# A change to a kernel

A Trainium2 kernel in Tile. Each change is traced through the code before it is run; then its result is given, and at the end why.

## The inputs

From the reference program:

~~~python
kernel_name = 'mk_recurrent_d2_jaxref_r8_d990b6'
~~~

The reference program's inputs, by name, type and shape:

~~~text
L0_attn_x: float32 [8, 1024, 128]
L0_attn_time_mix_k: float32 [1, 1, 128]
L0_attn_time_mix_v: float32 [1, 1, 128]
L0_attn_time_mix_r: float32 [1, 1, 128]
L0_attn_time_decay: float32 [16, 8]
L0_attn_time_first: float32 [16, 8]
L0_attn_Wk: float32 [128, 128]
L0_attn_Wv: float32 [128, 128]
L0_attn_Wr: float32 [128, 128]
L0_attn_Wo: float32 [128, 128]
L0_attn_ln_g: float32 [128]
L0_attn_ln_b: float32 [128]
L0_ffn_w_gate: float32 [352, 128]
L0_ffn_w_up: float32 [352, 128]
L0_ffn_w_down: float32 [128, 352]
L1_attn_Wq: float32 [1024, 128]
L1_attn_Wk: float32 [1024, 128]
L1_attn_Wv: float32 [1024, 128]
L1_attn_wq_conv: float32 [1024, 1, 4]
L1_attn_wk_conv: float32 [1024, 1, 4]
L1_attn_wv_conv: float32 [1024, 1, 4]
L1_attn_Wfa: float32 [128, 128]
L1_attn_Wfb: float32 [1024, 128]
L1_attn_Wb: float32 [8, 128]
L1_attn_Wga: float32 [128, 128]
L1_attn_Wgb: float32 [1024, 128]
L1_attn_A_log: float32 [8]
L1_attn_dt_bias: float32 [8, 128]
L1_attn_o_norm_w: float32 [128]
L1_attn_Wo: float32 [128, 1024]
L1_ffn_W1: float32 [4, 128, 512]
L1_ffn_b1: float32 [4, 512]
L1_ffn_W2: float32 [4, 512, 128]
L1_ffn_b2: float32 [4, 128]
L1_ffn_Wg: float32 [128, 4]
L1_ffn_bg: float32 [4]
~~~

## The kernel

This version passes the check below. Parts that the changes do not touch are left out, as marked.

~~~python
# ... lines 1 to 3 stand in the diff
from concourse import mybir
from concourse._compat import with_exitstack
F32 = mybir.dt.float32
I32 = mybir.dt.int32
AF = mybir.ActivationFunctionType
ALU = mybir.AluOpType
AX = mybir.AxisListType
PSUM = bass.MemoryType.PSUM
DRAM = bass.MemoryType.DRAM
P = 128
NBP = 4
NC4 = 4
H = 8
LN_EPS = 1e-5
FI = 352
FCH = ((0, 128), (128, 128), (256, 96))
# ... lines 20 to 23 left out
    def t(self, pool, shape, tag, dt=F32):
        return pool.tile(shape, dt, name=tag, tag=tag)
def make_ident(nc, ident):
    nc.gpsimd.memset(ident, 0.0)
    nc.gpsimd.affine_select(out=ident, in_=ident, pattern=[[-1, P]], compare_op=ALU.not_equal,
                            fill=1.0, base=0, channel_multiplier=1)
def rsqrt(k, pool, v, n, tag):
# ... lines 31 to 34 left out
    nc.vector.tensor_scalar(out=y.bitcast(I32), in0=y.bitcast(I32), scalar1=-1, scalar2=0x5F3759DF, op0=ALU.mult, op1=ALU.add)
    for _ in range(3):
        nc.gpsimd.tensor_tensor(out=t, in0=y, in1=y, op=ALU.mult)
        nc.gpsimd.tensor_tensor(out=t, in0=t, in1=v, op=ALU.mult)
        nc.gpsimd.tensor_scalar(out=t, in0=t, scalar1=-0.5, scalar2=1.5, op0=ALU.mult, op1=ALU.add)
# ... lines 40 to 60 left out
def load_weights(k, I, cst, c0, tmp, ps):
    nc = k.nc
    k.ident = k.t(cst, [P, P], "ident")
    make_ident(nc, k.ident)
    ld = nc.sync.dma_start
    def w(name, shape, src=None, eng=None, pool=None):
        a = k.t(pool or cst, shape, name)
        (eng or nc.sync).dma_start(out=a, in_=src if src is not None else I[name])
# ... lines 69 to 83 left out
    wo = w("wo0T", [P, P], pool=c0)
# ... lines 85 to 88 left out
    pb = k.t(ps, [P, 512], "g")
    nc.tensor.matmul(pb[:, :P], lhsT=bbc, rhs=wo, start=True, stop=True)
    k.bo0 = k.t(c0, [P, P], "bo0")
    nc.scalar.copy(k.bo0, pb[:, :P])
    nc.vector.tensor_scalar(out=wo, in0=wo, scalar1=lngb[:, 0:1], scalar2=None, op0=ALU.mult)
    pm = k.t(ps, [P, 512], "g")
    nc.tensor.matmul(pm[:, :P], lhsT=ones, rhs=wo, start=True, stop=True)
    k.wo0 = k.t(c0, [P, P], "wo0")
    nc.vector.tensor_tensor(out=k.wo0, in0=wo, in1=pm[:, :P], op=ALU.subtract)
    k.wgq = k.t(c0, [P, 2, FI], "wgq")
    for i, nm in enumerate(("wgate", "wup")):
        for o, n in FCH:
# ... lines 101 to 104 left out
            nc.tensor.transpose(pt[:, :n], r, k.ident[:n, :n])
            nc.scalar.copy(k.wgq[:, i, o:o + n], pt[:, :n])
# ... lines 107 to 110 left out
    for i, (o, n) in enumerate(FCH):
        pt = k.t(ps, [P, 512], "g")
        nc.tensor.transpose(pt[:n, :P], r[:, o:o + n], k.ident)
        nc.scalar.copy(k.wdq[:n, i, :], pt[:n, :P])
    k.cw = w("conv", [P, 2, H, 4])
    k.wfa = w("wfaT", [P, P])
    k.wfb = w("wfbT", [P, 1024])
    k.wb = w("wbT", [P, H])
    k.wga = w("wgaT", [P, P])
    al = w("alog", [P, H], I["alog"].to_broadcast([P, H]))
    k.negA = k.t(cst, [P, H], "negA")
    nc.scalar.activation(out=k.negA, in_=al, func=AF.Exp)
    nc.vector.tensor_scalar(out=k.negA, in0=k.negA, scalar1=-1.0, scalar2=None, op0=ALU.mult)
    k.dt = w("dt", [P, H])
    k.onw = w("onw", [P, 1])
    k.b1 = w("b1", [P, 4, 4])
# ... lines 127 to 138 left out
def layer0(k, I, D, ctx):
    tc, nc = k.tc, k.nc
    wk = ctx.enter_context(tc.tile_pool(name="p1", bufs=2))
    st1 = ctx.enter_context(tc.tile_pool(name="p1s", bufs=2))
    ps = ctx.enter_context(tc.tile_pool(name="ps1", bufs=8, space=PSUM))
# ... lines 144 to 147 left out
    G = lambda: k.t(ps, [P, 512], "g")
    for bp in range(NBP):
        prev = None
        for c in range(NC4):
            g = bp * 4 + c
            xg = k.t(wk, [P, 4, P], "xg")
            for b in range(2):
                nc.sync.dma_start(out=xg[:, 2 * b:2 * b + 2, :],
                                  in_=I["x"][2 * bp + b, 256 * c:256 * c + 256, :].rearrange("(j t) c -> t j c", t=P))
# ... lines 157 to 162 left out
            pt = G()
            for j in range(4):
                nc.tensor.transpose(pt[:, P * j:P * j + P], xn[:, j, :], k.ident)
            nc.scalar.copy(xnT[:, :, 1:257], pt.rearrange("p (b t) -> p b t", b=2))
            pr = []
            for i in range(3):
                q = G()
# ... lines 170 to 172 left out
                pr.append(q)
            kk = k.t(wk, [P, 512], "k0")
            nc.scalar.copy(kk, pr[0])
            kv = k.t(wk, [P, 512], "kv0")
            nc.vector.tensor_tensor(out=kv, in0=pr[1], in1=kk, op=ALU.mult)
            sc = k.t(wk, [P, 2, 256], "scan")
            for b in range(2):
                nc.vector.tensor_tensor_scan(
                    out=sc[:, b, :], data0=k.decay, data1=kv[:, 256 * b:256 * b + 256],
                    initial=0.0 if c == 0 else prev["scan"][:, b, 255:256], op0=ALU.mult, op1=ALU.add)
            o = k.t(wk, [P, 512], "o0")
            nc.vector.scalar_tensor_tensor(out=kv, in0=kv, scalar=k.tf[:, 0:1], in1=sc.rearrange("p b t -> p (b t)"),
                                           op0=ALU.mult, op1=ALU.add)
            nc.vector.tensor_tensor(out=o, in0=kv, in1=pr[2], op=ALU.mult)
            prev = {"xnT": xnT, "scan": sc}
            po = G()
            for j in range(4):
                nc.tensor.transpose(po[:, P * j:P * j + P], o[:, P * j:P * j + P], k.ident)
            mv = stats(k, st1, [po[:, P * j:P * j + P] for j in range(4)], "lno")
            vo = k.t(st1, [P, 4], "vo")
            nc.vector.tensor_scalar(out=vo, in0=mv[:, :, 1], scalar1=LN_EPS, scalar2=None, op0=ALU.add)
            rs = rsqrt(k, st1, vo, 4, "rso")
            pw = G()
            s = k.t(wk, [P, 4, P], "s0")
            for j in range(4):
                nc.tensor.matmul(pw[:, P * j:P * j + P], lhsT=o[:, P * j:P * j + P], rhs=k.wo0, start=True, stop=True)
                nc.vector.scalar_tensor_tensor(out=s[:, j, :], in0=pw[:, P * j:P * j + P], scalar=rs[:, j:j + 1],
                                               in1=k.bo0, op0=ALU.mult, op1=ALU.add)
            xq = k.t(wk, [P, 512], "xq")
            quant(k, wk, xn.rearrange("p j c -> p (j c)"), xq, 32, "qx")
            px = G()
            for j in range(4):
                nc.tensor.transpose(px[:, P * j:P * j + P], xq[:, P * j:P * j + P], k.ident)
            xqT = k.t(wk, [P, 512], "xqT")
            nc.scalar.copy(xqT, px)
            h = k.t(wk, [P, 4, FI], "h0")
            for j in range(4):
                pg, pu = G(), G()
# ... lines 211 to 216 left out
            hT = k.t(wk, [P, 4, 3, P], "hT")
            for j in range(4):
                ph = G()
                for i, (f, n) in enumerate(FCH):
                    nc.tensor.transpose(ph[:n, P * i:P * i + P], h[:, j, f:f + n], k.ident)
                nc.scalar.copy(hT[:, j, 0:2, :], ph[:, 0:256].rearrange("p (i t) -> p i t", i=2))
                nc.scalar.copy(hT[:96, j, 2, :], ph[:96, 256:384])
            pd = G()
            for j in range(4):
                for i, (f, n) in enumerate(FCH):
                    nc.tensor.matmul(pd[:, P * j:P * j + P], lhsT=hT[:n, j, i, :], rhs=k.wdq[:n, i, :],
# ... lines 228 to 232 left out
            x2 = k.t(wk, [P, 4, P], "x2")
            nc.vector.tensor_tensor(out=x2.rearrange("p j c -> p (j c)"), in0=gg,
                                    in1=xg.rearrange("p j c -> p (j c)"), op=ALU.add)
            nc.sync.dma_start(out=D["x2"][g], in_=x2)
            xn2 = layernorm(k, st1, wk, x2, "ln2")
            pt = G()
            for j in range(4):
                nc.tensor.transpose(pt[:, P * j:P * j + P], xn2[:, j, :], k.ident)
            xp = k.t(wk, [P, 2, 256], "xp1")
            nc.scalar.copy(xp.rearrange("p b t -> p (b t)"), pt)
            nc.sync.dma_start(out=D["xTp"][:, 2 * bp:2 * bp + 2, 3 + 256 * c:3 + 256 * c + 256], in_=xp)
def stats(k, pool, srcs, tag):
    nc = k.nc
    n = len(srcs)
    st = k.t(pool, [P, n, 6], tag + "_st")
    mv = k.t(pool, [P, n, 2], tag + "_mv")
    for j, s in enumerate(srcs):
        nc.vector.bn_stats(out=st[:, j, :], in_=s)
        nc.vector.bn_aggr(out=mv[:, j, :], in_=st[:, j, :])
    return mv
def layernorm(k, pool, wk, x, tag):
    nc = k.nc
    mv = stats(k, pool, [x[:, j, :] for j in range(4)], tag)
    v = k.t(pool, [P, 4], tag + "_v")
    nc.vector.tensor_scalar(out=v, in0=mv[:, :, 1], scalar1=LN_EPS, scalar2=None, op0=ALU.add)
    rs = rsqrt(k, pool, v, 4, tag)
    xn = k.t(wk, [P, 4, P], tag + "_xn")
    for j in range(4):
        nc.vector.tensor_scalar(out=xn[:, j, :], in0=x[:, j, :], scalar1=mv[:, j, 0:1], scalar2=rs[:, j:j + 1],
                                op0=ALU.subtract, op1=ALU.mult)
# ... lines 263 to 268 stand in the diff
        tc, nc = k.tc, k.nc
        E = ctx.enter_context
        pool = lambda name, bufs, **kw: E(tc.tile_pool(name=name, bufs=bufs, **kw))
        self.sb = pool("sb", 1)
        self.pj = pool("pj", 1, space=PSUM)
        self.lv = pool("lv", 1, space=PSUM)
        self.ep = pool("ep", 1, space=PSUM)
        self.gp = pool("gp", 2, space=PSUM)
# ... lines 277 to 291 stand in the diff
    def G(self):
        return self.k.t(self.gp, [P, 512], "g")
    def E(self):
        return self.k.t(self.ep, [P, 512], "e")
    def Q(self):
        return self.k.t(self.st, [P, 512], "q")
    def tab(self, inst):
        if self.last is not None:
            self.k.tc.add_manual_dep(inst.ins, self.last.name,
                                     mybir.DependencyInfo(mybir.DependencyClass.NoSync, mybir.DependencyReason.DATA),
# ... lines 302 to 361 stand in the diff
        return xp[:, j // 2, o:o + P]
    def conv(self, B, i):
        k, nc = self.k, self.k.nc
        V = nc.vector
# ... lines 366 to 371 stand in the diff
                q = 1 - n
                pp = k.t(self.pj, [P, 2, 512], "pj")
                for b in range(2):
                    nc.tensor.matmul(pp[:, b, :259], lhsT=w2[:, q, P * hl:P * hl + P], rhs=B["xp"][:, b, 0:259], start=True, stop=True)
                yt = self.t([P, 512], "y", 4)
                y = yt.rearrange("p (b t) -> p b t", b=2)
                w = k.cw[:, q, 2 * i + hl, :]
                nc.scalar.activation(out=y, in_=pp[:, :, 3:259], func=AF.Copy, scale=w[:, 3:4])
# ... lines 380 to 429 stand in the diff
            cs = slice(512 * hl, 512 * hl + 512)
            pz = self.E()
            nc.tensor.matmul(pz, lhsT=k.wfb[:, P * h:P * h + P], rhs=B["fa"], start=True, stop=True)
# ... lines 433 to 457 stand in the diff
            self.tab(nc.scalar.activation(out=a[:, cs], in_=r["sp"][:, cs], func=AF.Exp, scale=k.negA[:, h:h + 1]))
    def levels(self, B, i):
        k, nc = self.k, self.k.nc
        V = nc.vector
        r = B["pairs"][i]
        F, tot = r["F"], r["a"]
        M = self.t([P, 8, 162], "M")
        KB = self.t([P, 1024], "KB")
        A = self.t([P, 8, 96], "A")
        V.tensor_tensor(out=KB, in0=F[:, 0].rearrange("p h t -> p (h t)"), in1=tot, op=ALU.mult)
        Fm = F.rearrange("p i h t -> p i (h t)")
        for l in range(7):
            hh = 1 << l
            if l % 2 == 0:
                la = k.t(self.lv, [P, 512], "lv")
            for u in range(8):
                o = la[:, 256 * (l % 2) + 32 * u:256 * (l % 2) + 32 * u + 32]
                if l < 5:
                    for qd in range(4):
                        cs = slice(P * u + 32 * qd, P * u + 32 * qd + 32)
                        rh = Fm[:, :, cs].rearrange("p i (n s t) -> p i n s t", s=2, t=hh)[:, :, :, 1, :]
                        nc.tensor.matmul(o[32 * qd:32 * qd + 32].rearrange("p (i n t) -> p i n t", i=2, t=hh),
                                         lhsT=KB[:, cs], rhs=rh, start=True, stop=True, tile_position=(0, 32 * qd))
                else:
                    if l == 6:
                        o = la[:, 64 * u:64 * u + 64]
                    for b in range(0, P, 2 * hh):
                        L = slice(P * u + b, P * u + b + hh)
                        R = slice(P * u + b + hh, P * u + b + 2 * hh)
                        nc.tensor.matmul(o[b:b + hh], lhsT=KB[:, L], rhs=Fm[:, 1, R], start=True, stop=True,
                                         tile_position=(0, b))
                        nc.tensor.matmul(o[b + hh:b + 2 * hh], lhsT=Fm[:, 0, R], rhs=KB[:, L], start=True, stop=True,
                                         tile_position=(0, b + hh))
            nb = 512 // hh
            tl, tr = tot[:, 0:2 * nb:2], tot[:, 1:2 * nb:2]
            Fr = Fm.rearrange("p i (n s t) -> p i n s t", s=2, t=hh)[:, :, :, 1, :]
# ... lines 494 to 500 stand in the diff
                lv = la.rearrange("p (l u i e) -> p i l u e", l=2, u=8, i=2)
                for q in range(2):
                    o = 81 * q + 16 * (l - 1)
                    if l < 5:
                        nc.scalar.copy(M[:, :, o:o + 32].rearrange("p u (l e) -> p l u e", l=2), lv[:, q])
                    else:
                        nc.scalar.copy(M[:, :, o:o + 16], lv[:, q, 0])
            if l == 5:
# ... lines 509 to 514 stand in the diff
        kb = self.t([P, 8, P], "kbw")
        for hl in range(2):
            pk = k.t(self.lv, [P, 512], "lv")
# ... lines 518 to 523 stand in the diff
        M = B["pairs"][i]["M"]
# ... lines 525 to 533 stand in the diff
        U, vb = self.U, self.vb
        w = self.t([P, 32], "w")
        wn = self.t([P, 32], "wn")
        vb3 = vb.rearrange("p (a b) -> p a b", a=32)
        def fill(q):
            for half in range(2):
                pk = self.t([P, 16 * 81], "pk")
                nc.sync.dma_start(out=pk.rearrange("p (s e) -> p s e", s=16), in_=dM[:, 16 * half:16 * half + 16, 81 * q:81 * q + 81])
                o = 16 * half
                if q == 0:
                    nc.scalar.copy(w[:, o:o + 16], pk[:, 80:16 * 81:81])
                    nc.scalar.mul(wn[:, o:o + 16], w[:, o:o + 16], -1.0)
                else:
                    nc.scalar.copy(U[:, 33 * o:33 * o + 16 * 33 - 32:33], pk[:, 80:16 * 81:81])
                for l in range(5 - half):
                    hh = 1 << l
                    nb = max(8 // hh, 1)
                    src = view(pk, 16 * l + (8 if half else 0), [[2 * hh * 81 + hh, nb], [81, hh], [1, hh]])
                    dst = view(U, 33 * o + hh, [[2 * hh * 32 + 2 * hh, nb], [32, hh], [1, hh]])
                    if q == 0:
                        V.tensor_tensor(out=dst, in0=src, in1=view(wn, o, [[2 * hh, nb], [1, hh], [0, hh]]), op=ALU.mult)
# ... lines 555 to 566 stand in the diff
            for z in range(32 // (2 * n)):
                o = z * 2 * n * 33
                for t0 in range(0, n, hn):
                    for i0 in range(0, n, min(n, 1024 // (hn * (t0 + hn)))):
                        ni = min(n, 1024 // (hn * (t0 + hn)))
                        nk = t0 + hn
                        tmp = self.t([P, 1024], "tmp")
                        tv = tmp[:, :ni * hn * nk].rearrange("p (i t k) -> p i t k", t=hn, k=nk)
# ... lines 575 to 580 stand in the diff
                    for t0 in range(0, n, nt):
                        tmp = self.t([P, 1024], "tmp")
                        tv = tmp[:, :hn * nt * nk].rearrange("p (i t k) -> p i t k", t=nt, k=nk)
# ... lines 584 to 589 stand in the diff
        nc.scalar.copy(vt.rearrange("p (b a) -> p a b", a=32), va.rearrange("p (a b) -> p a b", a=32))
        fill(1)
        for nm, src in (("dV", va), ("dT", vt), ("dA", U)):
            B[nm] = k.t(self.dr, [4, 8, 4, 32, 32], nm)
            nc.sync.dma_start(out=B[nm].rearrange("i u q s t -> (i u q) (s t)"), in_=src)
# ... lines 595 to 605 stand in the diff
        for b in (0, 64):
            nc.sync.dma_start(out=af[b:b + 32, :, b + 32:b + 64], in_=B["dB"][i, b:b + 32, :, 0:32])
        for qd in range(4):
            rows = slice(32 * qd, 32 * qd + 32)
            nc.sync.dma_start(out=vf[rows, :, rows], in_=B["dV"][i, :, qd].rearrange("u s t -> s u t"))
            nc.sync.dma_start(out=af[rows, :, rows], in_=B["dA"][i, :, qd].rearrange("u s t -> s u t"))
# ... lines 612 to 617 stand in the diff
            L, R = slice(b, b + 32), slice(b + 32, b + 64)
            for u in range(8):
# ... lines 620 to 637 stand in the diff
        for u in range(8):
# ... lines 639 to 644 stand in the diff
                             tile_position=(0, 0))
        nc.scalar.copy(vf[L, :, R], pf[L].rearrange("p (u t) -> p u t", u=8))
    def values(self, B, i):
# ... lines 648 to 653 stand in the diff
            for b in range(2):
# ... lines 655 to 705 stand in the diff
            ga = B["ga"] = self.t([P, 512], "ga")
# ... lines 707 to 712 stand in the diff
        for c in range(2):
            pg = self.G()
            for b in range(2):
# ... lines 716 to 721 stand in the diff
        for pg in r["pg"]:
# ... lines 723 to 745 stand in the diff
            for b in range(2):
                for hl in range(2):
                    cs = slice(P * (2 * b + hl), P * (2 * b + hl) + P)
                    n = 4 * hl + 2 * b + c
# ... lines 750 to 769 stand in the diff
        pl = self.E()
        for j in range(4):
            nc.tensor.matmul(pl[:, 4 * j:4 * j + 4], lhsT=self.tok(xp, j), rhs=k.wg, start=True, stop=True)
# ... lines 773 to 778 stand in the diff
        V.tensor_tensor(out=oh, in0=lg, in1=mx.unsqueeze(2).to_broadcast([P, 4, 4]), op=ALU.is_equal)
        free = self.t([P, 4], "free")
        V.tensor_scalar(out=free, in0=oh[:, :, 0], scalar1=-1.0, scalar2=1.0, op0=ALU.mult, op1=ALU.add)
        for e in range(1, 4):
# ... lines 783 to 794 stand in the diff
        nc.scalar.copy(acc, pb)
# ... lines 796 to 833 stand in the diff
            nc.sync.dma_start(out=self.out[2 * bp + b, 256 * c:256 * c + 256, :].rearrange("(j t) c -> t j c", t=P),
                              in_=acc[:, 256 * b:256 * b + 256].rearrange("p (j c) -> p j c", j=2))
@with_exitstack
def tile_recurrent_d2(ctx, tc, I, out, debug=None):
    k = K(tc)
    E = ctx.enter_context
    cst = E(tc.tile_pool(name="cst", bufs=1))
    dr = E(tc.tile_pool(name="dr", bufs=1, space=DRAM))
    D = {"x2": k.t(dr, [16, P, 4, P], "dx2"), "wv": k.t(dr, [4, P, 4, 256], "dwv"), "xTp": k.t(dr, [P, 8, 1028], "dxTp")}
    with ExitStack() as c1:
        c0 = c1.enter_context(tc.tile_pool(name="c0", bufs=1))
        with tc.tile_pool(name="tmp", bufs=2) as tmp, tc.tile_pool(name="ps0", bufs=2, space=PSUM) as ps:
            load_weights(k, I, cst, c0, tmp, ps)
            value_weights(k, I, D, tmp)
        layer0(k, I, D, c1)
    with ExitStack() as c2:
        at = Attn(k, I, D, out, c2)
        at.run([4 * b + c for b in range(NBP) for c in range(NC4)])
_OUTS = [((8, 1024, 128), "float32")]
def lay(inputs):
    import numpy as np
# ... lines 855 to 866 left out
    d["conv"] = c(np.stack([g["L1_attn_w%s_conv" % n].reshape(8, 128, 4).transpose(1, 0, 2) for n in "qk"], 1))
# ... lines 868 to 874 left out
    d["w1"], d["w2"], d["b2"] = g["L1_ffn_W1"], g["L1_ffn_W2"], g["L1_ffn_b2"]
    d["b1"] = c(g["L1_ffn_b1"].reshape(4, 4, 128).transpose(2, 0, 1))
    d["wg"], d["bg"] = g["L1_ffn_Wg"], g["L1_ffn_bg"].reshape(1, 4)
    return d
def kernel(**inputs):
    import concourse.bacc as _bacc
    from concourse.bass_utils import run_bass_kernel_spmd as _run
    nc = _bacc.Bacc("TRN2", target_bir_lowering=False, num_devices=1)
    arrays, I = {}, {}
    for name, a in lay(inputs).items():
        arrays[f"in_{name}_dram"] = a
        I[name] = nc.dram_tensor(f"in_{name}_dram", a.shape, mybir.dt.from_np(a.dtype), kind="ExternalInput").ap()
# ... lines 887 to 892 left out
~~~

## The check

Each version is built for the chip and then run in the instruction-level simulator with its race detector on. The run must end, and the outputs must be finite and agree with the reference within bounds. A version can fail by a data race, a semaphore race, a deadlock, NaN or inf, wrong values, a read of memory that it has not written, or a refusal by the build. The simulator fills memory that was never written with NaN and refuses most reads of bytes that still belong to an earlier tile. Tile gives a tile its slot at its first write; tiles of one tag take their slots in the order in which the code first writes them, while other ready work may be reordered; a deadlock over slots is found when the kernel is built.

## Change 1, to the kernel above

~~~diff
--- before.py
+++ after.py
@@ -1,3 +1,4 @@
+import heapq
 from contextlib import ExitStack
 import concourse.bass as bass
 import concourse.tile as tile
@@ -263,6 +264,18 @@
     return xn
 def view(a, off, dims):
     return bass.AP(tensor=a.tensor, offset=a.offset + off, ap=[a.ap[0], *dims])
+SLOT = 48
+PLAN = (
+    (-8, 14, "prep", 0), (-7, 4.5, "beta", 0),
+    (-8, 30, "rates", None), (-7, 8, "softplus", None), (-6, 6.8, "decays", None),
+    (-7, 12, "conv", None), (-6, 0, "silu", None), (-6, 2.2, "stats", None), (-6, 8.5, "levels", None),
+    (-6, 35, "ship", None), (-6, 37, "solve", 3),
+    (-1, 25, "merge", None), (-1, 28, "keys", None),
+    (-1, 34, "values", None), (0, 2.5, "values_act", None),
+    (-1, 42, "gates", None), (0, 4.5, "gates_act", None),
+    (0, 3, "state", None), (0, 23, "output", None),
+    (0, 9, "route", 0), (0, 12, "expert", None), (1, 2.3, "combine", 3),
+)
 class Attn:
     def __init__(self, k, I, D, out, ctx):
         self.k, self.I, self.D, self.out = k, I, D, out
@@ -277,15 +290,16 @@
         self.st = pool("st", 2, space=PSUM)
         self.dr = pool("dr2", 2, space=DRAM)
         self.S = [self.t([P, H, P], "S%d" % b) for b in range(2)]
-        self.vf = [self.t([P, 8, P], "vf%d" % i) for i in range(2)]
-        self.af = [self.t([P, 8, P], "af%d" % i) for i in range(2)]
+        self.vf = self.t([P, 8, P], "vf")
+        self.af = self.t([P, 8, P], "af")
+        self.one = self.t([P, 1], "one")
+        nc.gpsimd.memset(self.one, 1.0)
         self.vt = self.t([P, 8, 64], "vt")
         self.vb = self.t([P, 1024], "vb")
         self.U = self.t([P, 1024], "U")
-        for a in self.vf + self.af + [self.vt, self.vb, self.U]:
+        for a in (self.vf, self.af, self.vt, self.vb, self.U):
             nc.gpsimd.memset(a, 0.0)
         nc.gpsimd.memset(self.vb[:, 0:1024:33], 1.0)
-        self.nv = 0
         self.last = None
     def t(self, shape, tag, bufs=1):
         return self.sb.tile(shape, F32, name=tag, tag=tag, bufs=bufs)
@@ -302,60 +316,49 @@
                                      reason="table order")
         self.last = inst.ins
     def run(self, batches):
-        todo = [(n, i) for n in range(len(batches)) for i in range(4)]
+        n = 4 * len(batches)
         Bs = {}
-        def batch(n):
-            if n not in Bs:
-                Bs[n] = self.prep(batches[n])
-            return Bs[n]
-        ahead = 5
-        def do(f, p):
-            if 0 <= p < len(todo):
-                f(batch(todo[p][0]), todo[p][1])
-        for p in range(-ahead - 2, len(todo)):
-            do(self.silu, p + ahead)
-            do(self.values_act, p)
-            do(self.gates_act, p)
-            do(self.decays, p + ahead)
-            do(self.softplus, p + ahead + 1)
-            do(self.state, p)
-            do(self.stats, p + ahead)
-            do(self.levels, p + ahead)
-            do(self.ship, p + ahead)
-            if p % 4 != 3:
-                do(self.merge, p + 1)
-            do(self.expert, p)
-            do(self.output, p)
-            if p % 4 == 3:
-                do(self.merge, p + 1)
-            do(self.conv, p + ahead + 1)
-            do(self.values, p + 1)
-            do(self.gates, p + 1)
-            do(self.rates, p + ahead + 2)
-    def prep(self, g):
-        k, nc = self.k, self.k.nc
-        bp, c = g // 4, g % 4
-        B = {"g": g}
+        queue = []
+        for p in range(n):
+            for slot, at, f, which in PLAN:
+                if which is None or which == p % 4:
+                    queue.append(((p + slot) * SLOT + at, len(queue), f, p))
+        heapq.heapify(queue)
+        while queue:
+            at, m, f, p = heapq.heappop(queue)
+            if isinstance(f, str):
+                if p // 4 not in Bs:
+                    Bs[p // 4] = {"g": batches[p // 4], "pairs": [{} for _ in range(4)]}
+                f = getattr(self, f)(Bs[p // 4], p % 4)
+                if f is None:
+                    continue
+            dt = next(f, None)
+            if dt is not None:
+                heapq.heappush(queue, (at + dt, m, f, p))
+    def prep(self, B, i):
+        k, nc = self.k, self.k.nc
+        bp, c = B["g"] // 4, B["g"] % 4
         xp = B["xp"] = self.t([P, 2, 260], "xp", 3)
         nc.sync.dma_start(out=xp, in_=self.D["xTp"][:, 2 * bp:2 * bp + 2, 256 * c:256 * c + 260])
+        yield 4
         fa = B["fa"] = self.t([P, 512], "fa")
         pf = self.E()
         nc.tensor.matmul(pf.rearrange("p (b t) -> p b t", b=2), lhsT=k.wfa, rhs=xp[:, :, 4:260], start=True, stop=True)
         nc.scalar.copy(fa, pf)
+        yield 2
         pb = self.E()
         for j in range(4):
             nc.tensor.matmul(pb[:, 8 * j:8 * j + 8], lhsT=self.tok(xp, j), rhs=k.wb, start=True, stop=True)
         be = B["beta"] = self.t([P, 4, H], "beta", 3)
-        bv = be.rearrange("p j h -> p (j h)")
-        self.tab(nc.scalar.activation(out=bv, in_=pb[:, :32], func=AF.Sigmoid))
-        B["ssk"] = self.t([P, H, 4], "ssk", 3)
-        B["ssq"] = self.t([P, H, 4], "ssq", 3)
+        nc.scalar.copy(be.rearrange("p j h -> p (j h)"), pb[:, :32])
+        B["ssq"] = self.t([P, 4, 8], "ssq", 4)
         dt = lambda shape, tag: self.k.t(self.dr, shape, tag)
         B["dM"] = dt([4, 8, 4, 32, 162], "dM")
         B["dB"] = dt([4, P, 8, 96], "dB")
         B["dK"] = dt([4, P, 8, P], "dK")
-        B["pairs"] = [{} for _ in range(4)]
-        return B
+    def beta(self, B, i):
+        be = B["beta"].rearrange("p j h -> p (j h)")
+        self.tab(self.k.nc.scalar.activation(out=be, in_=be, func=AF.Sigmoid))
     @staticmethod
     def tok(xp, j, shift=0):
         o = 3 - shift + P * (j % 2)
@@ -366,6 +369,7 @@
         r = B["pairs"][i]
         w2 = self.t([P, 2, 256], "wqk")
         nc.sync.dma_start(out=w2, in_=self.I["wqkvT"][:, 0:2, 256 * i:256 * i + 256])
+        yield 4
         r["y"] = []
         for hl in range(2):
             for n in range(2):
@@ -380,50 +384,52 @@
                 for j in range(3):
                     V.scalar_tensor_tensor(out=y, in0=pp[:, :, j:j + 256], scalar=w[:, j:j + 1], in1=y, op0=ALU.mult, op1=ALU.add)
                 r["y"].append(yt)
+                yield 6
     def silu(self, B, i):
         r = B["pairs"][i]
-        F = r["F"] = self.t([P, 2, 2, 512], "F", 6)
+        F = r["F"] = self.t([P, 2, 2, 512], "F", 7)
         for hl in range(2):
             for n in range(2):
                 self.tab(self.k.nc.scalar.activation(out=F[:, n, hl, :], in_=r["y"][2 * hl + n], func=AF.Silu))
+                yield .6
     def stats(self, B, i):
         k, nc = self.k, self.k.nc
         V = nc.vector
         r = B["pairs"][i]
         F = r["F"]
-        wd = r["wd"] = self.t([P, 2, 8], "wd", 3)
+        wd = r["wd"] = self.t([P, 2, 8], "wd", 2)
+        pp = self.Q()
         for hl in range(2):
-            h = 2 * i + hl
-            pp = k.t(self.pj, [P, 2, 512], "pj")
-            pk, pq = pp[:, 0, :], pp[:, 1, :]
+            q2, k2 = [self.t([P, 512], "y", 4) for _ in range(2)]
+            V.tensor_tensor(out=q2, in0=F[:, 0, hl], in1=F[:, 1, hl], op=ALU.mult)
+            nc.scalar.activation(out=k2, in_=F[:, 0, hl], func=AF.Square)
+            yield 1
+            for n, a in ((0, q2), (1, k2)):
+                for j in range(4):
+                    o = 8 * n + 4 * hl + j
+                    nc.tensor.matmul(pp[:, o:o + 1], lhsT=a[:, P * j:P * j + P], rhs=self.one, start=True, stop=True)
+            q2 = self.t([P, 512], "y", 4)
+            nc.scalar.activation(out=q2, in_=F[:, 1, hl], func=AF.Square)
+            yield 1
             for j in range(4):
-                cs = slice(P * j, P * j + P)
-                nc.tensor.transpose(pk[:, cs], F[:, 0, hl, cs], k.ident)
-                nc.tensor.transpose(pq[:, cs], F[:, 1, hl, cs], k.ident)
-            kn = self.t([P, 512], "L")
-            nc.scalar.copy(kn, pk)
-            jk = self.t([P, P], "junk")
-            jd = self.t([P, P], "junkd")
-            for j in range(4):
-                cs = slice(P * j, P * j + P)
-                nc.scalar.activation(out=jk, in_=pk[:, cs], func=AF.Square, accum_out=B["ssk"][:, h, j:j + 1])
-                nc.scalar.activation(out=jk, in_=pq[:, cs], func=AF.Square, accum_out=B["ssq"][:, h, j:j + 1])
-                V.scalar_tensor_tensor(out=jd, in0=pq[:, cs], scalar=1.0, in1=kn[:, cs], op0=ALU.mult,
-                                       op1=ALU.mult, accum_out=wd[:, 1, 4 * hl + j:4 * hl + j + 1])
+                o = 16 + 4 * hl + j
+                nc.tensor.matmul(pp[:, o:o + 1], lhsT=q2[:, P * j:P * j + P], rhs=self.one, start=True, stop=True)
+            yield 1
         v = self.t([P, 8], "kv_v", 2)
-        V.tensor_scalar(out=v, in0=B["ssk"][:, 2 * i:2 * i + 2, :].rearrange("p h j -> p (h j)"), scalar1=128e-6,
-                        scalar2=None, op0=ALU.add)
+        V.tensor_scalar(out=v, in0=pp[:, 8:16], scalar1=128e-6, scalar2=None, op0=ALU.add)
+        nc.scalar.copy(wd[:, 1], pp[:, 0:8])
+        nc.scalar.copy(B["ssq"][:, i], pp[:, 16:24])
         rv = self.t([P, 8], "kv_r", 2)
         V.reciprocal(rv, v)
         V.tensor_tensor(out=wd[:, 0].rearrange("p (h j) -> p h j", h=2), in0=rv.rearrange("p (h j) -> p h j", h=2),
                         in1=B["beta"][:, :, 2 * i:2 * i + 2].rearrange("p j h -> p h j"), op=ALU.mult)
         y = rsqrt(k, self.sb, v, 8, "kv")
-        ik = r["ik"] = self.t([P, 8], "ik", 8)
+        ik = r["ik"] = self.t([P, 8], "ik", 10)
         nc.gpsimd.tensor_tensor(out=ik, in0=y, in1=v, op=ALU.mult)
     def rates(self, B, i):
         k, nc = self.k, self.k.nc
         r = B["pairs"][i]
-        RR = r["sp"] = self.t([P, 1024], "R")
+        RR = r["sp"] = self.t([P, 1024], "R", 2)
         EE = r["E"] = self.t([P, 1024], "E")
         for hl in range(2):
             h = 2 * i + hl
@@ -433,25 +439,29 @@
             dt = k.dt[:, h:h + 1]
             nc.scalar.activation(out=EE[:, cs], in_=pz, func=AF.Abs, bias=dt)
             nc.scalar.activation(out=RR[:, cs], in_=pz, func=AF.Relu, bias=dt)
+            yield 3
     def softplus(self, B, i):
         k, nc = self.k, self.k.nc
         V = nc.vector
         r = B["pairs"][i]
         RR, EE = r["sp"], r["E"]
         self.tab(nc.scalar.activation(out=EE, in_=EE, func=AF.Exp, scale=-1.0))
+        yield 1
         for hl in range(2):
             cs = slice(512 * hl, 512 * hl + 512)
             L = self.t([P, 512], "L")
             self.tab(nc.scalar.activation(out=L, in_=EE[:, cs], func=AF.Ln, bias=1.0))
+            yield .6
             V.tensor_add(RR[:, cs], RR[:, cs], L)
             L = self.t([P, 512], "L")
             V.tensor_scalar(out=L, in0=EE[:, cs], scalar1=1.0, scalar2=-1.0, op0=ALU.add, op1=ALU.add)
             V.tensor_sub(EE[:, cs], EE[:, cs], L)
+            yield .6
         V.tensor_add(RR, RR, EE)
     def decays(self, B, i):
         k, nc = self.k, self.k.nc
         r = B["pairs"][i]
-        a = r["a"] = self.t([P, 1024], "a", 2)
+        a = r["a"] = self.t([P, 1024], "a")
         for hl in range(2):
             h = 2 * i + hl
             cs = slice(512 * hl, 512 * hl + 512)
@@ -494,7 +504,7 @@
             V.tensor_tensor(out=Fr, in0=Fr, in1=view(tl, 0, [[0, 2], [2, nb], [0, hh]]), op=ALU.mult)
             Kl = KB.rearrange("p (n s t) -> p n s t", s=2, t=hh)[:, :, 0, :]
             V.tensor_tensor(out=Kl, in0=Kl, in1=tr.unsqueeze(2).to_broadcast([P, nb, hh]), op=ALU.mult)
-            nt = self.t([P, nb], "tot%d" % l, 8 if l == 6 else 1)
+            nt = self.t([P, nb], "tot%d" % l, 10 if l == 6 else 1)
             V.tensor_tensor(out=nt, in0=tl, in1=tr, op=ALU.mult)
             tot = nt
             if l % 2 == 1:
@@ -509,6 +519,7 @@
                 nc.scalar.copy(A[:, :, 0:32], la[:, 256:512].rearrange("p (u e) -> p u e", u=8))
             if l == 6:
                 nc.scalar.copy(A[:, :, 32:96], la.rearrange("p (u e) -> p u e", u=8))
+            yield 3
         r["gam"] = tot
         r["M"] = M
         nc.sync.dma_start(out=B["dB"][i], in_=A)
@@ -518,6 +529,7 @@
             for j in range(4):
                 nc.tensor.transpose(pk[:, P * j:P * j + P], KB[:, 512 * hl + P * j:512 * hl + P * j + P], k.ident)
             nc.scalar.copy(kb[:, 4 * hl:4 * hl + 4, :], pk.rearrange("p (u d) -> p u d", u=4))
+            yield 2
         nc.sync.dma_start(out=B["dK"][i], in_=kb)
     def ship(self, B, i):
         nc = self.k.nc
@@ -525,9 +537,7 @@
         nc.scalar.copy(M[:, :, 80:162:81], B["pairs"][i]["wd"].rearrange("p q u -> p u q"))
         for qd in range(4):
             nc.sync.dma_start(out=B["dM"][i, :, qd].rearrange("u s e -> s u e"), in_=M[32 * qd:32 * qd + 32])
-        if i == 3:
-            self.solve(B)
-    def solve(self, B):
+    def solve(self, B, i):
         k, nc = self.k, self.k.nc
         V = nc.vector
         dM = B["dM"].rearrange("i u q s e -> (i u q) s e")
@@ -555,12 +565,14 @@
                     else:
                         nc.scalar.copy(dst, src)
         fill(0)
+        yield 4
         for t in range(1, 8):
             tmp = self.t([P, 1024], "tmp")
             tv = tmp[:, :4 * t * t].rearrange("p (z a b) -> p z a b", z=4, b=t)
             V.tensor_tensor(out=tv, in0=view(vb, 0, [[264, 4], [32, t], [1, t]]),
                             in1=view(U, t, [[264, 4], [0, t], [32, t]]), op=ALU.mult)
             V.tensor_reduce(out=view(vb, t, [[264, 4], [32, t]]), in_=tv, axis=AX.X, op=ALU.add)
+            yield 1.5
         Z = self.t([P, 256], "Z")
         for n in (8, 16):
             hn = n // 2
@@ -575,6 +587,7 @@
                         V.tensor_tensor(out=tv, in0=view(U, o + n + 32 * i0, [[32, ni], [0, hn], [1, nk]]),
                                         in1=view(vb, o + 33 * n + t0, [[0, ni], [1, hn], [32, nk]]), op=ALU.mult)
                         V.tensor_reduce(out=view(Z, n * i0 + t0, [[n, ni], [1, hn]]), in_=tv, axis=AX.X, op=ALU.add)
+                        yield ni * hn * nk * .0045
                 for i0 in range(0, n, hn):
                     nk = n - i0
                     nt = min(n, 1024 // (hn * nk))
@@ -584,6 +597,7 @@
                         V.tensor_tensor(out=tv, in0=view(vb, o + 32 * i0 + i0, [[32, hn], [0, nt], [1, nk]]),
                                         in1=view(Z, n * i0 + t0, [[0, hn], [1, nt], [n, nk]]), op=ALU.mult)
                         V.tensor_reduce(out=view(vb, o + 32 * i0 + n + t0, [[32, hn], [1, nt]]), in_=tv, axis=AX.X, op=ALU.add)
+                        yield hn * nt * nk * .0045
         va = self.t([P, 1024], "tmp")
         V.tensor_tensor(out=va.rearrange("p (a b) -> p a b", a=32), in0=vb3, in1=w.unsqueeze(1).to_broadcast([P, 32, 32]), op=ALU.mult)
         vt = self.t([P, 16 * 81], "pk")[:, :1024]
@@ -595,11 +609,7 @@
     def merge(self, B, i):
         k, nc = self.k, self.k.nc
         r = B["pairs"][i]
-        vf, af, vt = self.vf[self.nv % 2], self.af[self.nv % 2], self.vt
-        self.nv += 1
-        r["vf"], r["af"] = vf, af
-        kb = r["kb"] = self.t([P, 8, P], "kb")
-        nc.sync.dma_start(out=kb, in_=B["dK"][i])
+        vf, af, vt = self.vf, self.af, self.vt
         AK = self.t([P, 8, 96], "AK")
         nc.sync.dma_start(out=AK, in_=B["dB"][i])
         nc.sync.dma_start(out=af[0:64, :, 64:128], in_=B["dB"][i, 0:64, :, 32:96])
@@ -612,6 +622,7 @@
             if qd < 3:
                 cs = slice(32, 64) if qd == 1 else slice(0, 32)
                 nc.sync.dma_start(out=vt[rows, :, cs], in_=B["dT"][i, :, qd].rearrange("u s t -> s u t"))
+        yield 4
         fs = self.t([P, 8, 64], "fs")[:, :, 0:32]
         pf = self.G()
         for b in (0, 64):
@@ -620,18 +631,21 @@
                 nc.tensor.matmul(pf[L, 32 * u:32 * u + 32], lhsT=AK[R, u, 0:32], rhs=vf[R, u, R], start=True, stop=True,
                                  tile_position=(b + 32, b))
             nc.scalar.mul(fs[L], pf[L, 0:256].rearrange("p (u t) -> p u t", u=8), -1.0)
+        yield 2
         for b in (0, 64):
             L, R = slice(b, b + 32), slice(b + 32, b + 64)
             for u in range(8):
                 nc.tensor.matmul(pf[L, 256 + 32 * u:288 + 32 * u], lhsT=vt[L, u, 0:32], rhs=fs[L, u, :], start=True, stop=True,
                                  tile_position=(b, b))
             nc.scalar.copy(vf[L, :, R], pf[L, 256:512].rearrange("p (u t) -> p u t", u=8))
+        yield 2
         pt = self.G()
         L, R = slice(0, 32), slice(32, 64)
         for u in range(8):
             nc.tensor.matmul(pt[R, 32 * u:32 * u + 32], lhsT=fs[L, u, :], rhs=vt[L, u, 0:32], start=True, stop=True,
                              tile_position=(0, 32))
         nc.scalar.copy(vt[R, :, 0:32], pt[R, 0:256].rearrange("p (u t) -> p u t", u=8))
+        yield 2
         L, R = slice(0, 64), slice(64, 128)
         f2 = self.t([P, 8, 64], "fs")
         pf = self.G()
@@ -639,6 +653,7 @@
             nc.tensor.matmul(pf[L, 64 * u:64 * u + 64], lhsT=AK[R, u, 32:96], rhs=vf[R, u, R], start=True, stop=True,
                              tile_position=(64, 0))
         nc.scalar.mul(f2[L], pf[L].rearrange("p (u t) -> p u t", u=8), -1.0)
+        yield 2
         pf = self.G()
         for u in range(8):
             nc.tensor.matmul(pf[L, 64 * u:64 * u + 64], lhsT=vt[L, u, :], rhs=f2[L, u, :], start=True, stop=True,
@@ -648,6 +663,7 @@
         k, nc = self.k, self.k.nc
         wv = self.t([P, 4, 256], "wv")
         nc.sync.dma_start(out=wv, in_=self.D["wv"][i])
+        yield 4
         pp = B["pairs"][i]["pv"] = k.t(self.pj, [P, 2, 512], "pj")
         for c in range(2):
             pv = pp[:, c, :]
@@ -655,51 +671,64 @@
                 for j in range(4):
                     nc.tensor.matmul(pv[:, 256 * b:256 * b + 256], lhsT=self.tok(B["xp"], 2 * b + c, 3 - j), rhs=wv[:, j, :],
                                      start=(j == 0), stop=(j == 3))
+                yield 2
     def values_act(self, B, i):
         r = B["pairs"][i]
-        vN = r["vN"] = self.t([P, 2, 2, 2, P], "vN", 2)
+        vN = r["vN"] = self.t([P, 2, 2, 2, P], "vN")
         for c in range(2):
             self.tab(self.k.nc.scalar.activation(out=vN[:, c].rearrange("p b h d -> p (b h d)"), in_=r["pv"][:, c, :], func=AF.Silu))
+            yield 1
     def state(self, B, i):
         k, nc = self.k, self.k.nc
         V = nc.vector
         r = B["pairs"][i]
-        F, kb, vN, vf, af = r["F"], r["kb"], r["vN"], r["vf"], r["af"]
+        F, kb, vN, vf, af = r["F"], r["kb"], r["vN"], self.vf, self.af
         if i == 0 and B["g"] % 4 == 0:
             for s in self.S:
                 nc.gpsimd.memset(s, 0.0)
         so = r["so"] = self.t([P, 2, 2, 2], "so", 2)
         jk = self.t([P, P], "junk")
+        Sm = self.t([P, 512], "Sm")
         Q = [(b, hl, slice(P * (2 * b + hl), P * (2 * b + hl) + P)) for b in range(2) for hl in range(2)]
         for c in range(2):
             cols = lambda q, hl, b: F[:, q, hl, P * (2 * b + c):P * (2 * b + c) + P]
+            S0 = [self.S[b][:, 2 * i + hl, :] if c == 0 else Sm[:, cs] for b, hl, cs in Q]
+            S1 = [self.S[b][:, 2 * i + hl, :] if c == 1 else Sm[:, cs] for b, hl, cs in Q]
             pr = self.Q()
-            for b, hl, cs in Q:
-                nc.tensor.matmul(pr[:, cs], lhsT=cols(0, hl, b), rhs=self.S[b][:, 2 * i + hl, :], start=True, stop=True)
+            for (b, hl, cs), S in zip(Q, S0):
+                nc.tensor.matmul(pr[:, cs], lhsT=cols(0, hl, b), rhs=S, start=True, stop=True)
+            yield 1.5
             rr = self.t([P, 512], "rr")
             for b, hl, cs in Q:
                 u = 4 * hl + 2 * b + c
                 V.scalar_tensor_tensor(out=rr[:, cs], in0=vN[:, c, b, hl, :], scalar=r["ik"][:, u:u + 1], in1=pr[:, cs],
                                        op0=ALU.mult, op1=ALU.subtract)
+            yield 1.5
             pu = self.Q()
             for b, hl, cs in Q:
                 nc.tensor.matmul(pu[:, cs], lhsT=vf[:, 4 * hl + 2 * b + c, :], rhs=rr[:, cs], start=True, stop=True)
+            yield 1.5
             u = self.t([P, 512], "u")
             nc.scalar.copy(u, pu)
-            pq = self.Q()
-            for b, hl, cs in Q:
-                nc.tensor.matmul(pq[:, cs], lhsT=cols(1, hl, b), rhs=self.S[b][:, 2 * i + hl, :], start=True, stop=False)
-                nc.tensor.matmul(pq[:, cs], lhsT=af[:, 4 * hl + 2 * b + c, :], rhs=u[:, cs], start=False, stop=True)
+            yield 1
             pS = self.Q()
             for b, hl, cs in Q:
                 nc.tensor.matmul(pS[:, cs], lhsT=kb[:, 4 * hl + 2 * b + c, :], rhs=u[:, cs], start=True, stop=True)
-            for b, hl, cs in Q:
-                S = self.S[b][:, 2 * i + hl, :]
+            yield 1.5
+            for (b, hl, cs), S, Sn in zip(Q, S0, S1):
                 n = 4 * hl + 2 * b + c
-                V.scalar_tensor_tensor(out=S, in0=S, scalar=r["gam"][:, n:n + 1], in1=pS[:, cs], op0=ALU.mult, op1=ALU.add)
+                V.scalar_tensor_tensor(out=Sn, in0=S, scalar=r["gam"][:, n:n + 1], in1=pS[:, cs], op0=ALU.mult, op1=ALU.add)
+            pq = self.Q()
+            for (b, hl, cs), S in zip(Q, S0):
+                nc.tensor.matmul(pq[:, cs], lhsT=cols(1, hl, b), rhs=S, start=True, stop=False)
+                nc.tensor.matmul(pq[:, cs], lhsT=af[:, 4 * hl + 2 * b + c, :], rhs=u[:, cs], start=False, stop=True)
+            yield 2.5
             nc.scalar.copy(vN[:, c].rearrange("p b h d -> p (b h d)"), pq)
             for b, hl, cs in Q:
                 nc.scalar.activation(out=jk, in_=vN[:, c, b, hl, :], func=AF.Square, accum_out=so[:, hl, b, c:c + 1])
+    def keys(self, B, i):
+        kb = B["pairs"][i]["kb"] = self.t([P, 8, P], "kb")
+        self.k.nc.sync.dma_start(out=kb, in_=B["dK"][i])
     def gates(self, B, i):
         k, nc = self.k, self.k.nc
         if i == 0:
@@ -707,6 +736,7 @@
             pg = self.G()
             nc.tensor.matmul(pg.rearrange("p (b t) -> p b t", b=2), lhsT=k.wga, rhs=B["xp"][:, :, 3:259], start=True, stop=True)
             nc.scalar.copy(ga, pg)
+        yield 2
         wgb = self.t([P, 256], "wgb")
         nc.sync.dma_start(out=wgb, in_=self.I["wgbT"][:, 256 * i:256 * i + 256])
         B["pairs"][i]["pg"] = []
@@ -716,6 +746,7 @@
                 nc.tensor.matmul(pg[:, 256 * b:256 * b + 256], lhsT=B["ga"][:, P * (2 * b + c):P * (2 * b + c) + P], rhs=wgb,
                                  start=True, stop=True)
             B["pairs"][i]["pg"].append(pg)
+            yield 1
     def gates_act(self, B, i):
         r = B["pairs"][i]
         r["sg"] = []
@@ -723,23 +754,24 @@
             sg = self.t([P, 512], "sg", 2)
             self.tab(self.k.nc.scalar.activation(out=sg, in_=pg, func=AF.Sigmoid))
             r["sg"].append(sg)
+            yield .6
     def output(self, B, i):
         k, nc = self.k, self.k.nc
         V = nc.vector
         r = B["pairs"][i]
         o, so = r["vN"], r["so"]
-        if i == 0:
-            B["s1"] = self.t([P, 512], "s1")
         wo = self.t([P, 2, P], "wo")
         nc.sync.dma_start(out=wo, in_=self.I["wo1T"][:, 2 * i:2 * i + 2, :])
         nc.gpsimd.tensor_scalar(out=wo, in0=wo, scalar1=k.onw[:, 0:1], scalar2=None, op0=ALU.mult)
         v = self.t([P, 8], "ov", 2)
-        nc.gpsimd.tensor_scalar(out=v, in0=B["ssq"][:, 2 * i:2 * i + 2, :].rearrange("p h j -> p (h j)"), scalar1=128e-5 * P,
+        nc.gpsimd.tensor_scalar(out=v, in0=B["ssq"][:, i], scalar1=128e-5 * P,
                                 scalar2=16384e-11 * P, op0=ALU.mult, op1=ALU.add)
         nc.gpsimd.tensor_tensor(out=v, in0=v, in1=so.rearrange("p h b c -> p (h b c)"), op=ALU.add)
         nc.gpsimd.tensor_scalar(out=v, in0=v, scalar1=1.0 / P, scalar2=None, op0=ALU.mult)
         y = rsqrt(k, self.sb, v, 8, "oy")
-        pw = self.G()
+        yield 5
+        if i == 0:
+            B["s1"] = self.t([P, 2, 2, P], "s1")
         for c in range(2):
             sg = r["sg"][c]
             pt = self.G()
@@ -750,20 +782,22 @@
                     V.scalar_tensor_tensor(out=sg[:, cs], in0=o[:, c, b, hl, :], scalar=y[:, n:n + 1], in1=sg[:, cs],
                                            op0=ALU.mult, op1=ALU.mult)
                     nc.tensor.transpose(pt[:, cs], sg[:, cs], k.ident)
+            yield 1.5
             oT = self.t([P, 512], "oT")
             nc.scalar.copy(oT, pt)
+            yield 1
+            pw = self.G()[:, 0:256]
             for b in range(2):
-                j = 2 * b + c
                 for hl in range(2):
-                    nc.tensor.matmul(pw[:, P * j:P * j + P], lhsT=oT[:, P * (2 * b + hl):P * (2 * b + hl) + P], rhs=wo[:, hl, :],
+                    nc.tensor.matmul(pw[:, P * b:P * b + P], lhsT=oT[:, P * (2 * b + hl):P * (2 * b + hl) + P], rhs=wo[:, hl, :],
                                      start=(hl == 0), stop=(hl == 1))
-        if i == 0:
-            nc.scalar.copy(B["s1"], pw)
-        else:
-            V.tensor_tensor(out=B["s1"], in0=B["s1"], in1=pw, op=ALU.add)
-        if i == 3:
-            self.combine(B)
-    def route(self, B):
+            yield 1.5
+            s1, pw = B["s1"][:, :, c, :], pw.rearrange("p (b d) -> p b d", b=2)
+            if i == 0:
+                nc.scalar.copy(s1, pw)
+            else:
+                V.tensor_tensor(out=s1, in0=s1, in1=pw, op=ALU.add)
+    def route(self, B, i):
         k, nc = self.k, self.k.nc
         V = nc.vector
         xp = B["xp"]
@@ -773,6 +807,7 @@
         lg = self.t([P, 4, 4], "lg")
         V.tensor_tensor(out=lg, in0=pl[:, 0:16].rearrange("p (j e) -> p j e", j=4),
                         in1=k.bg.unsqueeze(1).to_broadcast([P, 4, 4]), op=ALU.add)
+        yield 2
         mx = self.t([P, 4], "mx")
         V.tensor_reduce(out=mx, in_=lg, axis=AX.X, op=ALU.max)
         oh = B["oh"] = self.t([P, 4, 4], "oh")
@@ -783,12 +818,14 @@
             V.tensor_tensor(out=oh[:, :, e], in0=oh[:, :, e], in1=free, op=ALU.mult)
             if e < 3:
                 V.tensor_tensor(out=free, in0=free, in1=oh[:, :, e], op=ALU.subtract)
-        acc = B["acc"] = self.t([P, 512], "acc")
+        yield 4
+        acc = B["acc"] = self.t([P, 512], "acc", 2)
         po = self.E()
         ohT = self.t([P, 512], "w2")[:4]
         for j in range(4):
             nc.tensor.transpose(po[:4, P * j:P * j + P], oh[:, j, :], k.ident)
         nc.scalar.copy(ohT, po[:4, :])
+        yield 1
         pb = self.E()
         for j in range(4):
             nc.tensor.matmul(pb[:, P * j:P * j + P], lhsT=ohT[:, P * j:P * j + P], rhs=k.b2, start=True, stop=True)
@@ -796,38 +833,45 @@
     def expert(self, B, e):
         k, nc = self.k, self.k.nc
         V = nc.vector
-        if e == 0:
-            self.route(B)
-        xp, oh, acc = B["xp"], B["oh"], B["acc"]
         w1 = self.t([P, 512], "w1")
         nc.sync.dma_start(out=w1, in_=self.I["w1"][e])
         w2 = self.t([P, 4, P], "w2")
         nc.sync.dma_start(out=w2, in_=self.I["w2"][e].rearrange("(b p) d -> p b d", p=P))
+        yield 4
+        xp = B["xp"]
         for b in range(2):
             hT = []
-            for f in range(4):
-                ph = self.E()
-                nc.tensor.matmul(ph[:, :256], lhsT=w1[:, P * f:P * f + P], rhs=xp[:, b, 3:259], start=True, stop=True)
-                hf = self.t([P, 256], "hf", 4)
-                self.tab(nc.scalar.activation(out=hf, in_=ph[:, :256], func=AF.Gelu, bias=k.b1[:, e, f:f + 1]))
-                hT.append(hf)
+            for f in range(0, 4, 2):
+                ph = self.E().rearrange("p (f t) -> p f t", f=2)
+                hf = self.t([P, 2, 256], "hf", 2)
+                for n in range(2):
+                    nc.tensor.matmul(ph[:, n, :], lhsT=w1[:, P * (f + n):P * (f + n) + P], rhs=xp[:, b, 3:259], start=True, stop=True)
+                yield 1
+                for n in range(2):
+                    self.tab(nc.scalar.activation(out=hf[:, n, :], in_=ph[:, n, :], func=AF.Gelu, bias=k.b1[:, e, f + n:f + n + 1]))
+                    hT.append(hf[:, n, :])
+                yield 2
             py = self.E()
             for j in range(2):
                 for f in range(4):
                     nc.tensor.matmul(py[:, P * j:P * j + P], lhsT=hT[f][:, P * j:P * j + P], rhs=w2[:, f, :],
                                      start=(f == 0), stop=(f == 3))
+            yield 3
+            oh, acc = B["oh"], B["acc"]
             for j in range(2):
                 cs = slice(256 * b + P * j, 256 * b + P * j + P)
                 V.scalar_tensor_tensor(out=acc[:, cs], in0=py[:, P * j:P * j + P], scalar=oh[:, 2 * b + j, e:e + 1],
                                        in1=acc[:, cs], op0=ALU.mult, op1=ALU.add)
-    def combine(self, B):
+            yield 1
+    def combine(self, B, i):
         nc = self.k.nc
         V = nc.vector
         acc = B["acc"]
         self.tab(nc.scalar.activation(out=acc, in_=acc, func=AF.Silu))
-        x2 = self.t([P, 512], "w1")
+        x2 = self.t([P, 512], "x2")
         nc.sync.dma_start(out=x2, in_=self.D["x2"][B["g"]].rearrange("p j c -> p (j c)"))
-        V.tensor_mul(acc, acc, B["s1"])
+        yield 3
+        V.tensor_mul(acc, acc, B["s1"].rearrange("p b c d -> p (b c d)"))
         V.tensor_add(acc, acc, x2)
         bp, c = B["g"] // 4, B["g"] % 4
         for b in range(2):
~~~

### Trace

1. Hunks in order.
- `heapq` and `PLAN`: code order now comes from a time-ordered heap, `(p + slot) * SLOT + at`, and each generator resumes at `at + dt`.
- Attn init: single `vf`/`af`, new `one`.
- `run`, `prep`, `beta`: `ssq` becomes [P,4,8] with 4 slots.
- `conv`, `silu`: `F` goes to 7 slots.
- `stats`: matmuls against `one` into a `q` bank, scratch in tag `y`.
- `rates`, `softplus`, `decays`: `R` 2, `a` 1.
- `levels`, `solve`: yields; `ship` no longer calls `solve`; `tot6` goes to 10, as does `ik` in `stats`.
- `merge`, `keys`: `kb` loaded separately.
- `values`, `state`: new `Sm`, `vN` 1.
- `gates`, `output`: `s1` reshaped, `pw` per c.
- `route`, `expert`, `combine`: split into separate plan entries; `acc` 2, `hf` [P,2,256] with 2, `x2` its own tag.

2. Producers before consumers, times relative to T = 48p. `silu` runs at -288 to -286.2. `stats` starts at -285.8 and ends after six yields of 1 at -279.8. `levels` overwrites `F` from -279.5, so the squares see the unscaled values. `decays` is at -281.2, before `levels` reads `r["a"]`. `ship` at -253 follows the last yield of `levels` (7*3 + 2*2 from -279.5 = -254.5), and `r["M"]` is set by then.

3. `F` with 7 slots: first write -288, last read by `pq` of c=1 at about +19.5. The seventh successor writes at +48, so it is enough. `xp` with 3: written -370, last read by expert 3 at 144+29 = 173; the third successor writes at 206. `fa`: last read by rates of pair 3 at -207, next write -174. These close.

4. Does `solve` finish before `merge` reads `B["dV"]`? It starts at 144-251 = -107. Its yields sum to 4 + 10.5 + about 6.9 (n=8, two z) + about 27.6 (n=16) = 49, giving -58. `merge` of pair 0 starts at -23. The key exists.

5. Single `vf`/`af`: `state` uses them last at 19.5, and the next pair's `merge` issues its DMAs at 25. They are persistent tiles, so their dependencies are tracked too. `kb`: last read about 18, `keys` of the next pair at 28. Both close.

6. `state` with `Sm`: for c=0, `S0` is `self.S` and `S1` is `Sm`; for c=1 the reverse. `pq` reads `S0`, which the update into `Sn` does not touch. The state ends in `self.S`. Arithmetic matches the old order of query before update.

7. Tag `q`, 2 banks, shared by `stats` (pair p+6) and `state` (pair p). First writes: `pr` 3, `pp` 3.2, `pu` 6, `pS` 8.5, `pq` 10. `pr` is read at 4.5, before `pu`; `pp` is read at 8.2, before `pS`; `pu` is read at 7.5. At most two are live. In `stats`, each column of `pp` is a complete start/stop matmul, so a later start clearing bits in the bank loses no partial sum; the PSUM page says `first_mm` clears bits, not data.

8. Tag `g`, 2 banks: output `pt` 28 to 29.5, merge `pf` 29 to 31, output `pw` 30.5 to 32, output `pt` 32 to 33.5, merge `pt` 33, output `pw` 34.5 to 36, merge `pf` 35 and 37. Never three live. The gates banks, 44 and 45, are read at 52.5 and 53.1, before the next 76. Tag `pj`: conv at 16, 22, 28, 34, values at 38 until 51.5. This closes.

9. Tag `e`, one bank. Expert, started at 12 and resumed at 16: `ph` 16 read 17, `ph` 19 read 20, `py` 22 read 25; then `ph` 26 and 29, `py` 32 read 35. Rates of p+8 first writes its second `pz` at 33, between `py`'s write and its read. Is that a cycle? The readers of `py` are vector instructions needing `oh` and `acc`, nothing from this `pz`, so they can run and release the bank. Closed for this pair of tiles, provided `acc` can be produced.

10. That proviso leads to `route`. It starts at 9 for p % 4 == 0; `yield 2` gives 11 and `yield 4` gives 15. At 15 it runs `po = self.E()`, `ohT = self.t([P, 512], "w2")[:4]`, the transposes into `po`, then `nc.scalar.copy(ohT, po[:4, :])`. `pb` follows at 16.
Expert e=0 starts at 12: `w2 = self.t([P, 4, P], "w2")` and the DMA into it. Both use tag `w2`, and the helper's default is `bufs=1`. Before the change `expert` called `self.route(B)` first and only then created `w2`. Now, in code order, the first write of the expert's `w2` (12) precedes the first write of `ohT` (15).

11. Follow p=0. Expert's `w2` takes the only `w2` slot. `ohT` can be written only once that tile is released, after its last readers, the matmuls `rhs=w2[:, f, :]` into `py` at 22 (b=0) and at 32 (b=1). Each `py`, and each `ph` before it, comes from `self.E()`, the single bank of tag `e`. First writes of tag `e` in code order are `pl` 9, `po` 15, `pb` 16, `ph` 16, and so on to `py`. `po` holds the bank until its only reader, the copy into `ohT`, has run.
So the copy waits for slot `w2`, slot `w2` waits for `py`, `py` waits for the `e` bank behind `po`, and `po` waits for the copy.

12. Can reordering break it? Expert's `ph` and `py` cannot pass `po`, since tiles of one tag are first written in code order, and likewise `ohT` cannot pass the expert's `w2`. Could the tie at 16 matter? No: `po` at 15 is already ahead of every expert bank. Could another `w2` slot exist? The name appears in both calls without a bufs argument. The cycle stands on every schedule.

13. Remaining places. `output`: `pw` column P*b goes to `s1[:, :, c, :]`, and flattening (b c d) gives j = 2b+c as before. `combine` reads `acc` at 194.3, after the last expert's 179; `x2` has its own tag. `one` is a [P,1] SBUF moving operand, memset on GpSimd, legal. Growth in SBUF from `F`, `R` and `acc` is partly offset by dropped `vf`, `af` and `vN` copies; the total cannot be formed from the printed lines.

14. Weighing: data flow, PSUM liveness of `q`, `g`, `pj` and the state arithmetic hold. The one fault found is the four-link slot cycle of step 11, certain and independent of timing, arising at the first `route`/`expert` pair. The forecast is that the build finds a deadlock over slots. A space refusal is a lesser possibility.

Verdict before the run: it deadlocks (chance of passing: 4 in 100).

### Result

The version deadlocked.

~~~text
DeadlockException: Deadlock detected!
Tile w1_8099 (needed by I-8100, InstDMACopy from kernel.py::837) is waiting for a slot of tag 'w1' (without tag= or offset=, a tile's tag is its name) of pool 'sb' (bufs=1); all of that tag's slots are held by w1_7354.
Tile xp_10393 (needed by I-10394, InstDMACopy from kernel.py::342) is waiting for a slot of tag 'xp' (without tag= or offset=, a tile's tag is its name) of pool 'sb' (bufs=3); all of that tag's slots are held by xp_4389, xp_5443, xp_7375.
Tile x2_13168 (needed by I-13169, InstDMACopy from kernel.py::872) is waiting for a slot of tag 'x2' (without tag= or offset=, a tile's tag is its name) of pool 'sb' (bufs=1); all of that tag's slots are held by x2_10150.
Tile w2_7416 (needed by I-7421, InstTensorCopy from kernel.py::827) is waiting for a slot of tag 'w2' (without tag= or offset=, a tile's tag is its name) of pool 'sb' (bufs=1); all of that tag's slots are held by w2_7356.
Tile ov_9834 (needed by I-9835, InstTensorScalarPtr from kernel.py::767) is waiting for a slot of tag 'ov' (without tag= or offset=, a tile's tag is its name) of pool 'sb' (bufs=2); all of that tag's slots are held by ov_8302, ov_9088.
Tile kb_8416 (needed by I-8417, InstDMACopy from kernel.py::731) is waiting for a slot of tag 'kb' (without tag= or offset=, a tile's tag is its name) of pool 'sb' (bufs=1); all of that tag's slots are held by kb_7703.
Tile wqk_8883 (needed by I-8884, InstDMACopy from kernel.py::371) is waiting for a slot of tag 'wqk' (without tag= or offset=, a tile's tag is its name) of pool 'sb' (bufs=1); all of that tag's slots are held by wqk_8103.
Tile wo_9085 (needed by I-9086, InstDMACopy from kernel.py::764) is waiting for a slot of tag 'wo' (without tag= or offset=, a tile's tag is its name) of pool 'sb' (bufs=1); all of that tag's slots are held by wo_8299.
[cut]
~~~

## Trying a fix

Steps 10 and 11 found this. The message, cut at its end, has w2_7416 (the copy at line 827) waiting for the one `w2` slot, held by w2_7356, the expert's weights; w1_8099 waits behind the same expert. The route must write and read `ohT` before 12.

~~~diff
--- before.py
+++ after.py
@@ -275,5 +275,5 @@
     (-1, 42, "gates", None), (0, 4.5, "gates_act", None),
     (0, 3, "state", None), (0, 23, "output", None),
-    (0, 9, "route", 0), (0, 12, "expert", None), (1, 2.3, "combine", 3),
+    (0, 3, "route", 0), (0, 12, "expert", None), (1, 2.3, "combine", 3),
 )
 class Attn:
~~~

Route now runs at 3, 5, 9 and 10, so `ohT` is written at 9 and read at 10, before the expert's `w2` at 12 and its first `ph` at 16. The previous expert reads `w2` last at -16 and `oh` at -13. The `e` banks at 3, 9 and 10 meet no other user. No space is added. What remains is a second fault hidden behind this deadlock, such as one in left-out lines; the other printed tags close on recount. Chance of passing: 83 in 100.

The patched version passed the check.

The run confirms that writing and reading `ohT` before 12 clears the deadlock; the patched version was not run on a chip. The patch cures the fault for the check and gives up only the planned start of `route`, 3 in place of 9. "The route must write and read `ohT` before 12" is too strong: a tag of its own for `ohT` would also break the ring, provided that one more tile fits in `sb`, which no run tested.

## Why change 1 failed

Tiles of one tag are first written in code order, as the check states, so an earlier holder of a single slot must be releasable without the later tile. Here it was not, also because the second `py` needs the first one read into `acc`, which starts from `pb` and so from `ohT`.

On a chip. The build stops while the instructions are being ordered, so no program exists and nothing reaches a chip.

The trace in hindsight. The forecast before the first run was right, and steps 10 to 12 decided it. The printed part of the message shows the `w2` pair but not tag `e`, so that link rests on the code. Step 9 left open whether `acc` could be produced, and the code answers that it could not. Step 13 could not form the space total. The patched version changes one start time and adds no tile, and its pass shows that the space and the slot schedules of `q`, `g` and `pj` hold for the check.

To carry over. When a change splits a nested call into separately timed generators, list each tag that both parts use, with its number of slots. Add up the yields to see which first write comes first, then check that the release of the slot which the later tile takes does not need that later tile.
